# A change to a kernel

A Trainium2 kernel in raw Bass for eight cores. Each change is traced through the code before it is run; then its result is given, and at the end why.

## The inputs

From the reference program:

~~~python
kernel_name = 'mk_xattn_ffn_d4_seqx_r8_328d9b'
~~~

The reference program's inputs, by name, type and shape, before any split over the cores:

~~~text
x: float32 [32, 64, 128]
ctx_1024: float32 [32, 64, 128]
mask_BxS2_if0: int32 [32, 64]
L0_xattn_Wq: float32 [128, 128]
L0_xattn_bq: float32 [128]
L0_xattn_Wk: float32 [128, 128]
L0_xattn_bk: float32 [128]
L0_xattn_Wv: float32 [128, 128]
L0_xattn_bv: float32 [128]
L0_xattn_Wo: float32 [128, 128]
L0_xattn_bo: float32 [128]
L0_ffn_U1: float32 [128, 32]
L0_ffn_V1: float32 [32, 512]
L0_ffn_b1: float32 [512]
L0_ffn_U2: float32 [512, 32]
L0_ffn_V2: float32 [32, 128]
L0_ffn_b2: float32 [128]
L1_xattn_W_ih: float32 [512, 256]
L1_xattn_W_hh: float32 [512, 128]
L1_xattn_b_ih: float32 [512]
L1_xattn_b_hh: float32 [512]
L1_xattn_Wq: float32 [128, 128]
L1_xattn_Wout: float32 [128, 256]
L1_xattn_b_out: float32 [128]
L1_ffn_up: float32 [8, 256, 128]
L1_ffn_gate: float32 [8, 256, 128]
L1_ffn_down: float32 [8, 128, 256]
L1_ffn_router: float32 [8, 128]
L1_ffn_w_up_s: float32 [256, 128]
L1_ffn_w_gate_s: float32 [256, 128]
L1_ffn_w_down_s: float32 [128, 256]
L2_xattn_igate_kernel: float32 [384, 4]
L2_xattn_igate_bias: float32 [4]
L2_xattn_fgate_kernel: float32 [384, 4]
L2_xattn_fgate_bias: float32 [4]
L2_xattn_outnorm_scale: float32 [128]
L2_ffn_w1: float32 [512, 128]
L2_ffn_conv_w: float32 [512, 1, 3]
L2_ffn_conv_b: float32 [512]
L2_ffn_w2: float32 [128, 512]
L3_xattn_Wk: float32 [128, 128]
L3_xattn_bk: float32 [128]
L3_xattn_Wv: float32 [128, 128]
L3_xattn_bv: float32 [128]
L3_xattn_Wq: float32 [128, 128]
L3_xattn_bq: float32 [128]
L3_xattn_Woff: float32 [80, 128]
L3_xattn_boff: float32 [80]
L3_xattn_Wo: float32 [128, 128]
L3_xattn_bo: float32 [128]
L3_ffn_Wr: float32 [128, 8]
L3_ffn_rb: float32 [8]
L3_ffn_W1: float32 [8, 128, 256]
L3_ffn_W2: float32 [8, 256, 128]
L3_ffn_W3: float32 [8, 128, 256]
L3_ffn_Ws1: float32 [128, 256]
L3_ffn_Ws2: float32 [256, 128]
L3_ffn_Ws3: float32 [128, 256]
~~~

## The kernel

This version passes the check below. Parts that the changes do not touch are left out, as marked.

~~~python
import numpy as np
import concourse.bass as bass
import concourse.mybir as mybir
from concourse.bass_utils import run_bass_kernel_spmd
from contextlib import ExitStack
F32 = mybir.dt.float32
BF16 = mybir.dt.bfloat16
I32 = mybir.dt.int32
ALU = mybir.AluOpType
ACT = mybir.ActivationFunctionType
AX = mybir.AxisListType
NCORES = 8
B_ALL, T, D = 32, 64, 128
B = B_ALL // NCORES
TOK = B * T
LN_EPS, HEAD_EPS = 1e-5, 1e-6
GE = "sem-ge"
MAGIC = 1.5 * 2.0 ** 23
BIG = 1e30
SPLIT = T // 2
# ... lines 21 to 23 left out
NB = B * SPLIT
E, HID = 8, 256
KH = HID // 128
FF, RANK = 512, 32
FB = FF // 128
# ... lines 29 to 31 left out
HEADS, HD, NK = 16, 8, 5
HH = HEADS // 2
PTS = HEADS * NK
PAIRS = B // 2
def spread(ap, axis, n):
    shape = list(ap.shape)
    return ap.unsqueeze(axis).broadcast_to(shape[:axis] + [n] + shape[axis:])
def cut(i, n):
    return slice(i * n, i * n + n)
PACKS = {
    "first": [("ident", 128, 128), ("centre", 128, 128), ("mean", 128, 128), ("x", 128, TOK), ("cT", 128, TOK)],
    "attn": [("wq", 128, R * 32), ("wk", 128, R * 32), ("wv", 128, R * 32), ("wo", 128, 4 * 128),
             ("bq", 128, R), ("bk", 128, R), ("bv", 128, R), ("bo", 128, 1)],
    "ffn": [("u1", 128, RANK), ("v1", RANK, FF), ("u2", 128, FB * RANK), ("v2", RANK, D), ("b1", 128, FB), ("b2", 128, 1)],
    "lstm": [("w_x", 128, 512), ("w_a", 128, 512), ("w_h", 128, 512), ("l_wq", 128, 128), ("wout_c", 128, 128),
             ("wout_h", 128, 128), ("b_out", 128, 32), ("b_ih", 128, 512), ("b_hh", 128, 512), ("rowmask", 2, 4 * 32),
             ("colmask", 2, T + 1), ("rowsel", 128, B)],
    "moe1": [("router1", 128, E), ("up1", 128, E * HID), ("gate1", 128, E * HID), ("down1", 128, E * HID),
             ("up1s", 128, HID), ("gate1s", 128, HID), ("down1s", 128, HID), ("rank", 128, E)],
    "mid": [("gw", 128, 3 * 2 * NH), ("gb", 128, 2 * NH), ("scale", 128, 1), ("headmean", 128, 128), ("headcentre", 128, 128),
            ("heads", 128, NH), ("tri", 128, 128), ("causal", 128, 128), ("pick128", NH, NH * 128), ("pick32", NH, 128),
# ... lines 53 to 60 stand in the diff
PIECES = {"mid": 4, "moe1": 8, "moe2": 8}
PICK_PARTS = 3
def build(nc, w, mask, out):
    ctx = ExitStack()
    with ctx:
        def sb(name, shape, dt=F32):
            return ctx.enter_context(nc.sbuf_tensor(name, shape, dt))
        def sem(name):
            return ctx.enter_context(nc.semaphore(name))
        ps = ctx.enter_context(nc.psum_tensor("ps", [128, 8, 512], F32))
        v, loaded = {}, {}
        tiles = {}
        for pack, parts in PACKS.items():
            tiles[pack] = sb("pack_" + pack, [128, sum(c for _, _, c in parts)])
            loaded[pack] = sem("loaded_" + pack)
# ... lines 76 to 80 left out
        mask_loaded = sem("mask_loaded")
        out_stored = sem("out_stored")
# ... lines 83 to 87 left out
        cT = v["cT"]
        ident = v["ident"]
        eps_ln, eps_head = sb("eps_ln", [128, 1]), sb("eps_head", [128, 1])
        consts_ready = sem("consts_ready")
        x_done = sem("x_done")
# ... lines 93 to 95 left out
        v_step, p_step = sem("v_step"), sem("p_step")
        counts = {"v": 0, "p": 0}
        def begin(ins):
            counts["v"] += 1
            ins.then_inc(v_step, 1)
        def end(ins):
            return ins.wait_op(v_step, counts["v"], GE)
        def step(ins):
            begin(end(ins))
        def pstep(pool, ins):
            counts["p"] += 1
            ins.then_inc(p_step, 1)
            pool.wait_ge(p_step, counts["p"])
        LNB = 3
        ln_q, ln_r = sb("ln_q", [128, TOK]), sb("ln_r", [128, TOK])
        ln_centred, ln_squared, ln_var, ln_std, ln_done = [sem("ln_" + s) for s in ("centred", "squared", "var", "std", "done")]
        def ln_index(c, which):
            return 5 + 5 * c + which
        def ln_tensor(pe, h, n, src, cols, centre="centre", mean="mean", alone=False):
            nc.tensor.matmul(ps[:, LNB, 0:cols], v[centre], src, start=True, stop=True).then_inc(ln_centred, 1)
# ... lines 116 to 118 left out
            nc.tensor.matmul(ps[:, LNB, 256:256 + cols], v[mean], ln_q[:, 0:cols], start=True, stop=True).wait_op(ln_squared, n + 1, GE).then_inc(ln_var, 1)
# ... lines 120 to 138 left out
        HAT = NK * HH * T
        shared = sb("shared", [128, 3 * HAT])
# ... lines 141 to 253 left out
        def a1_values(dve, h):
            if h >= 1:
                dve.wait_ge(a1_attended, h)
            for r in range(2):
                half = slice(64 * r, 64 * r + 64)
# ... lines 259 to 264 left out
        def a1_add(dve, part):
# ... lines 266 to 269 left out
            for j in range(B):
                ins = nc.vector.scalar_tensor_tensor(xs[:, j], y[:, j], v["bo"], xs[:, j], ALU.add, ALU.add)
# ... lines 272 to 329 left out
        def f2_scalar(act, at, part):
# ... lines 331 to 334 left out
            for k in range(FB):
                nc.scalar.activation(f2_h[:, k, 0:n], ps[:, 3 + k, 0:n], ACT.Gelu_apprx_tanh,
                                     bias=v["b1"][:, k:k + 1]).wait_op(f2_h_ready, FB * part + k + 1, GE).then_inc(f2_gelu_ready, 1)
# ... lines 338 to 436 left out
        GATES, SC = (0, 1), 2
# ... lines 438 to 463 left out
        L_TOTAL, FILL, FILL_BEFORE, FILL_AFTER = 72, 384, 4, 5
        def l_gpsimd(pool):
# ... lines 466 to 479 left out
            for k in range(3):
# ... lines 481 to 483 left out
                ins = nc.gpsimd.memset(l_ones16[row, :], 1.0)
# ... lines 485 to 489 left out
        def l_pre_tensor(pe):
            have(pe, "lstm")
            nc.tensor.matmul(ps[:, SC, 0:TOK], v["l_wq"], cT, start=True, stop=True).then_inc(l_pre_ready, 1)
            for k in range(2):
                for b in range(B):
                    keys = cT[:, T * b + 32 * k:T * b + 32 * k + 32]
# ... lines 496 to 512 left out
        total = ps[:, SC, L_TOTAL:L_TOTAL + 1]
# ... lines 514 to 522 left out
        def l_fill(count):
            for _ in range(count):
                nc.tensor.matmul(ps[:, SC, 128:128 + FILL], l_fill16[:, 0:128], l_fill16[:, 0:FILL], start=True, stop=True)
# ... lines 526 to 604 left out
        mx_ident = sb("mx_ident", [128, 128], BF16)
# ... lines 606 to 617 left out
        def mx_picks_gpsimd(pool):
# ... lines 619 to 621 left out
            rows = PICK_PARTS * E
# ... lines 623 to 633 left out
        def mx_tensor(pe, h, c, second):
# ... lines 635 to 647 left out
            def weight(kind, e, k):
# ... lines 649 to 651 left out
            def turn():
# ... lines 653 to 708 left out
        def mx_vector(dve, h, c, second, route):
# ... lines 710 to 726 left out
            def product(i):
                if i >= 2:
                    dve.wait_ge(mx_down, 9 * n + i - 1)
                th = mx_th[i % 2][:, 0:KH * cols]
                nc.vector.scalar_tensor_tensor(th, th, 1.0, ps[:, GATE_BANK[i % 2], 0:KH * cols], ALU.add,
                                               ALU.mult).wait_op(mx_tanh_ready, 9 * n + i + 1, GE).then_inc(mx_product, 1)
                dve.wait_ge(mx_product, 9 * n + i + 1)
                nc.vector.tensor_tensor(mx_hid[i % 2][:, 0:KH * cols], th, ps[:, up_bank[i % ahead], 0:KH * cols], ALU.mult).wait_op(mx_up_ready, 9 * n + i + 1, GE).then_inc(mx_hid_ready, 1)
# ... lines 735 to 760 left out
        def mx_scalar(act, h, c, second):
# ... lines 762 to 764 left out
            for i in range(len(ITEMS)):
# ... lines 766 to 768 left out
                nc.scalar.activation(mx_th[i % 2][:, 0:KH * cols], ps[:, GATE_BANK[i % 2], 0:KH * cols], ACT.Tanh,
                                     scale=0.5).wait_op(mx_gate_ready, 9 * n + i + 1, GE).then_inc(mx_tanh_ready, 1)
# ... lines 771 to 785 left out
        def m8_route(h, dve, logits, tiles_, size, n):
# ... lines 787 to 807 left out
            for part in range(PICK_PARTS):
                mine = mx_wtok[0:size, 0:tiles_, cut(part, E)]
                ins = nc.vector.tensor_copy(mine, here(m_w))
# ... lines 811 to 896 left out
        def l5_vector(dve, h0, c):
# ... lines 898 to 915 left out
            for i in range(PAIRS):
                e = l5_e[i][:, :, 0:nq]
                yield h0 + 4 + i
                begin(nc.vector.tensor_tensor(e, ps[:, 6 + i, 0:NH * nq].rearrange("p (h s) -> p h s", h=NH), spread(l5_g[:, i, :], 2, nq), ALU.add).wait_op(l5_mb, 2 * c + i + 1, GE))
                end(nc.vector.tensor_tensor(e.rearrange("p h (b t) -> p h b t", b=2), e.rearrange("p h (b t) -> p h b t", b=2), spread(causal, 1, NH), ALU.min)).then_inc(l5_log, 1)
# ... lines 921 to 932 left out
            end(nc.vector.tensor_tensor(l5_h[:, 0:cols], ps[:, 6, 0:cols], n, ALU.mult)).then_inc(l5_h_ready, 1)
        def l5_scalar(act, h0, c):
# ... lines 935 to 940 left out
            nc.scalar.activation(fa, f, ACT.Abs).wait_op(l5_gcopied, c + 1, GE).then_inc(l5_abs, 1)
            nc.scalar.activation(fa, fa, ACT.Exp, scale=-1.0).wait_op(l5_abs, 3 * c + 1, GE).then_inc(l5_abs, 1)
            nc.scalar.activation(fa, fa, ACT.Ln, bias=1.0).wait_op(l5_abs, 3 * c + 2, GE).then_inc(l5_abs, 1)
            for i in range(PAIRS):
                e = l5_e[i][:, :, 0:nq]
                yield h0 + 5 + i
                nc.scalar.activation(e, e, ACT.Exp).wait_op(l5_log, 2 * c + i + 1, GE).then_inc(l5_d, 1)
            nc.scalar.activation(l5_en[:, 0:cols], ps[:, LNB, 0:cols], ACT.Exp, scale=-1.0).wait_op(l5_fmb, c + 1, GE).then_inc(l5_en_ready, 1)
            yield h0 + 7
            nc.scalar.activation(l5_n[:, 0:cols], ps[:, 6, 256:256 + cols], ACT.Abs).wait_op(l5_sums, 2 * c + 2, GE).then_inc(l5_abs_ready, 1)
        hn = sb("hn", [128, PAIRS * QA])
        def l5_add_vector(dve, c):
            a0, a1 = RANGE_A[c]
            xs = x_bt[:, :, a0:a1]
            nc.vector.scalar_tensor_tensor(xs, hn[:, 0:B * (a1 - a0)].rearrange("p (b t) -> p b t", b=B), v["scale"], xs, ALU.mult, ALU.add).wait_op(ln_done, ln_index(c, 2) + 1, GE).then_inc(x_done, 1)
# ... lines 956 to 958 left out
        b6_abs, b6_mean, b6_wscale = [sb("b6_" + k, [128, 2]) for k in ("abs", "mean", "wscale")]
        b6_ones = sb("b6_ones", [128, 128])
# ... lines 961 to 965 left out
        (b6_wstep, b6_wsum, b6_w_ready, b6_padded, b6_x_turned, b6_xq_ready, b6_xq_turned, b6_xqt_ready, b6_up, b6_u_ready, b6_mid, b6_conv, b6_tanh, b6_silu,
         b6_h_turned, b6_hq_ready, b6_hq_turned, b6_hqt_ready, b6_out) = [sem("b6_" + s) for s in (
             "wstep", "wsum", "w_ready", "padded", "x_turned", "xq_ready", "xq_turned", "xqt_ready", "up", "u_ready", "mid", "conv", "tanh", "silu",
             "h_turned", "hq_ready", "hq_turned", "hqt_ready", "out")]
        def b6_setup_gpsimd(pool):
            nc.gpsimd.memset(b6_u[:, :, :, :], 0.0).then_inc(b6_padded, 1)
            nc.gpsimd.memset(b6_ones[:, :], 1.0).then_inc(b6_padded, 1)
        def b6_weight_sums(dve):
            have(dve, "mid")
            for k in range(2):
                nc.vector.tensor_reduce(b6_abs[:, k:k + 1], b6_w[k], AX.X, ALU.add, apply_absolute_value=True).then_inc(b6_wstep, 1)
# ... lines 977 to 983 stand in the diff
            for k in range(2):
                yield at + 1 + 3 * k
                step(nc.vector.tensor_scalar(b6_w[k], b6_w[k], b6_wscale[:, k:k + 1], MAGIC, ALU.mult, ALU.add))
                yield at + 2 + 3 * k
                step(nc.vector.tensor_scalar(b6_w[k], b6_w[k], MAGIC, 1.0, ALU.subtract, ALU.min))
                yield at + 3 + 3 * k
                end(nc.vector.tensor_scalar(b6_w[k], b6_w[k], -1.0, b6_mean[:, k:k + 1], ALU.max, ALU.mult)).then_inc(b6_w_ready, 1)
        def quantise(c, turned, m, dst, src, size, groups, least, back):
            amax, scale, worth = [t[m][0:size, 0:groups] for t in (b6_amax, b6_scale, b6_back)]
            begin(nc.vector.tensor_reduce(amax, src, AX.X, ALU.max, apply_absolute_value=True).wait_op(turned, c + 1, GE))
# ... lines 994 to 997 left out
            for j in range(groups):
                step(nc.vector.tensor_scalar(dst[:, j], src[:, j], scale[:, j:j + 1], MAGIC, ALU.mult, ALU.add))
                ins = nc.vector.tensor_scalar(dst[:, j], dst[:, j], MAGIC, worth[:, j:j + 1], ALU.subtract, ALU.mult)
# ... lines 1001 to 1003 left out
        def b6_tensor(pe, h, c):
# ... lines 1005 to 1007 left out
            pe.wait_ge(ln_done, ln_index(c, 3) + 1)
# ... lines 1009 to 1037 left out
        def b6_vector(dve, h6, c):
# ... lines 1039 to 1044 left out
            for k in range(FB):
# ... lines 1046 to 1048 left out
                begin(nc.vector.scalar_tensor_tensor(y, b6_u[:, k, :, r0:r1], taps[:, k, 0:1], y, ALU.mult, ALU.add).wait_op(b6_mid, FB * c + k + 1, GE))
                end(nc.vector.scalar_tensor_tensor(y, b6_u[:, k, :, r0 + 2:r1 + 2], taps[:, k, 2:3], y, ALU.mult, ALU.add)).then_inc(b6_conv, 1)
# ... lines 1051 to 1057 left out
            nc.vector.tensor_tensor(xs, ps[:, 6, 0:NB].rearrange("p (b t) -> p b t", b=B), xs, ALU.add).wait_op(b6_out, c + 1, GE).then_inc(x_done, 1)
        def b6_scalar(act, h, c):
# ... lines 1060 to 1063 left out
            nc.scalar.copy(b6_xqt[:, 0:cols], ps[:, 5, 0:cols]).wait_op(b6_xq_turned, c + 1, GE).then_inc(b6_xqt_ready, 1)
            yield h + 2
            act.wait_ge(b6_padded, 1)
            for k in range(FB):
                nc.scalar.copy(b6_u[:, k, :, a0 + 1:a1 + 1], ps[:, 6 + k // 2, cut(k % 2, cols)].rearrange("p (b t) -> p b t", b=B)).wait_op(b6_up, FB * c + 2 * (k // 2) + 2, GE).then_inc(b6_u_ready, 1)
            yield h + 3
            for k in range(FB):
                nc.scalar.activation(b6_h[:, k, :].rearrange("p (b t) -> p b t", b=B), b6_u[:, k, :, r0 + 1:r1 + 1], ACT.Identity,
                                     scale=taps[:, k, 1:2], bias=v["cb"][:, k:k + 1]).wait_op(b6_u_ready, FB * c + k + 1, GE).then_inc(b6_mid, 1)
            yield h + 5
# ... lines 1074 to 1295 stand in the diff
        ALL, WIDE, LAST = (0, 1, 2), (0, 2), (2,)
# ... lines 1297 to 1303 stand in the diff
                SLOTS.append(next(s for s in range(SLOTS[-1] + 1, SLOTS[-1] + 4) if s % 3 in thirds))
        def later_tensor(pe, c):
            a0, a1, na = width(c, False)
            r0, r1, _ = width(c, True)
            def norm(stage, which, src, cols, *weights):
# ... lines 1309 to 1313 left out
                yield from ln_tensor(pe, AT[stage], ln_index(c, which), src, cols, *weights)
# ... lines 1315 to 1323 left out
            yield from b6_tensor(pe, AT["ffn6"], c)
# ... lines 1325 to 1355 left out
            yield from d7_tensor(pe, AT["attn7"], c)
        def last_tensor(pe):
            yield AT["norm8"]
            pe.wait_ge(x_done, done(1, 6))
            pe.wait_ge(d7_added, 2)
            yield from ln_tensor(pe, AT["norm8"], LN_MIX8, x, TOK, alone=True)
# ... lines 1362 to 1433 left out
        def _(pool):
            a1_zero_gpsimd(pool)
            l_gpsimd(pool)
            for h in ROUNDS[1]:
                a1_normalise(nc.gpsimd, h)
            b6_setup_gpsimd(pool)
# ... lines 1440 to 1447 stand in the diff
            drain(ln_tensor(pe, 0, 0, x, TOK))
            have(pe, "attn")
            a1_project(pe, A1_ORDER.index(A1_K))
            pe.wait_ge(ln_done, 1)
            a1_project(pe, A1_ORDER.index(A1_Q))
# ... lines 1453 to 1456 left out
            pe.wait_ge(ln_done, 3)
            l_gates_x(0).then_inc(l_gates_ready, 1)
            rest, meanwhile, pending = in_thirds((early_tensor(pe, 1), early_slot), (prepare_tensor(pe), early_slot), (later_tensor(pe, 0), later_slot))
            for t in range(T):
                if t + 1 == RANGE_0[1][0]:
                    pe.wait_ge(ln_done, 5)
# ... lines 1463 to 1468 left out
        def _(dve):
# ... lines 1470 to 1481 left out
            drain(d7_vector(dve, AT["attn7"], 1))
            drain(last_vector(dve))
        @block.scalar
        def _(act):
            act.wait_ge(consts_ready, 2)
            drain(ln_scalar(act, 0, 0, TOK, eps_ln))
# ... lines 1488 to 1493 left out
            drain(d7_scalar(act, AT["attn7"], 1))
            drain(last_scalar(act))
def constants():
    eye = np.eye(128, dtype=np.float32)
    head = np.kron(np.eye(NH, dtype=np.float32), np.ones((DH, DH), np.float32))
    tri = np.kron(np.eye(2, dtype=np.float32), np.triu(np.ones((T, T), np.float32)))
    rowmask = np.ones((2, 4, 32), np.float32)
# ... lines 1501 to 1503 left out
    colmask = np.zeros((2, T + 1), np.float32)
    colmask[0, :T], colmask[1, T] = -BIG, -BIG
    rowsel = np.zeros((128, B), np.float32)
    for j in range(B):
        rowsel[32 * j + j, j] = 1
# ... lines 1509 to 1518 stand in the diff
        "rank": np.tile(np.arange(E, 0, -1, dtype=np.float32), (128, 1)),
        "headmean": head / np.float32(DH), "headcentre": eye - head / np.float32(DH), "heads": head[:, ::DH],
        "tri": tri, "causal": (tri - 1) * np.float32(BIG), "reset": reset,
# ... lines 1522 to 1531 stand in the diff
    rows = lambda n: np.broadcast_to(a[n].reshape(1, -1), (128, a[n].size))
    o = {}
    for k in "qkv":
        wide = np.zeros((128, R, 32), np.float32)
        wide[:, :, :DR] = a["L0_xattn_W" + k].T.reshape(128, R, DR)
        o["w" + k] = wide.reshape(128, -1)
        tall = np.zeros((B, 32, R), np.float32)
        tall[:, :DR] = a["L0_xattn_b" + k].reshape(R, DR).T
        o["b" + k] = tall.reshape(128, R)
    wo = np.zeros((4, 32, 4, 128), np.float32)
# ... lines 1542 to 1567 left out
    o["router2"], o["rb"] = a["L3_ffn_Wr"], rows("L3_ffn_rb")
    gate = np.concatenate([a["L2_xattn_igate_kernel"], a["L2_xattn_fgate_kernel"]], 1)
    o["gw"] = gate.reshape(3, 128, 2 * NH).transpose(1, 0, 2).reshape(128, -1)
    o["gb"] = np.concatenate([rows("L2_xattn_igate_bias"), rows("L2_xattn_fgate_bias")], 1)
    o["scale"] = col("L2_xattn_outnorm_scale")
    o["w1"] = a["L2_ffn_w1"].T
    o["w2"] = a["L2_ffn_w2"].T.reshape(FB, 128, 128).transpose(1, 0, 2).reshape(128, -1)
    o["taps"] = a["L2_ffn_conv_w"].reshape(FB, 128, 3).transpose(1, 0, 2).reshape(128, -1)
# ... lines 1576 to 1583 stand in the diff
    at = 0
    for name, rows, columns in parts:
        whole[:rows, at:at + columns] = values[name]
        at += columns
    return whole
def build_program():
# ... lines 1590 to 1592 left out
    out = nc.dram_tensor("out_x", (D, TOK), F32, kind="ExternalOutput").ap()
    build(nc, w, mask, out)
    return nc
def kernel(**inputs):
    a = {n: np.asarray(t) for n, t in inputs.items()}
    shared = constants() | laid_out(a)
    maps = []
    kept = {n: pack(PACKS[n], shared) for n in PACKS if n not in ("first", "mid")}
    for core in range(NCORES):
        mine = slice(B * core, B * core + B)
# ... lines 1603 to 1613 left out
~~~

## The check

Each version is built for the chip and then run in the instruction-level simulator with its race detector on. The run must end, and the outputs must be finite and agree with the reference within bounds. A version can fail by a data race, a semaphore race, a deadlock, NaN or inf, wrong values, a read of memory that it has not written, or a refusal by the build. The simulator fills memory that was never written with NaN and refuses most reads of bytes that still belong to an earlier tile. The race detector takes semaphore waits and drains, with what follows from them, as order. Queue order serves between TensorE's matmuls and transposes, except in the row-tile case below; on another engine it does not order a compute instruction's write after an earlier compute instruction's read, whatever the distance. It also counts as data races, when nothing orders them, two engines on one PSUM bank and 32-partition quadrant, reads included; two matmuls from different row tiles of one tiling mode into one bank and quadrant; and two Pool instructions in which different Q7 cores both read or both write the same 16 partitions, the cores being counted from each operand's start partition. A wait on an engine's compute instruction covers its earlier compute instructions. Most reads of SBUF or PSUM bytes last written under another tensor's name are refused, padding included.

## Change 1, to the kernel above

~~~diff
--- before.py
+++ after.py
@@ -53,8 +53,8 @@
             ("reset", NH, TOK), ("ctok", 128, PAIRS * D),
             ("w1", 128, FF), ("w2", 128, FF), ("taps", 128, FB * 3), ("cb", 128, FB),
             ("k_w", 128, 128), ("v_w", 128, 128), ("q_w", 128, 128), ("off_w", 128, PTS), ("o_w", 128, 128),
-            ("k_b", 128, 1), ("v_b", 128, D), ("q_b", 128, 1), ("o_b", 128, 1), ("off_b", 128, PTS),
-            ("ref", 128, PTS), ("keys", 128, T), ("loc", 128, 2), ("kmask", 128, 4), ("vmask", 128, 2 * 4)],
+            ("k_b", 128, D), ("v_b", 128, D), ("q_b", 128, 1), ("q_row", 128, D), ("o_b", 128, 1), ("off_b", 128, PTS),
+            ("ref", 128, PTS), ("minus_key", 128, 1), ("loc", 128, 2)],
     "moe2": [("router2", 128, E), ("rb", 128, E), ("up2", 128, E * HID), ("gate2", 128, E * HID), ("down2", 128, E * HID),
              ("up2s", 128, HID), ("gate2s", 128, HID), ("down2s", 128, HID)],
 }
@@ -977,7 +977,7 @@
         def b6_weight_means(pe):
             pe.wait_ge(b6_wstep, 2)
             pe.wait_ge(b6_padded, 2)
-            nc.tensor.matmul(ps[:, 7, 500:502], b6_ones[:, :], b6_abs[:, :], start=True, stop=True).wait_op(d7_kt_ready, 1, GE).then_inc(b6_wsum, 1)
+            nc.tensor.matmul(ps[:, 7, 500:502], b6_ones[:, :], b6_abs[:, :], start=True, stop=True).wait_op(d7_kr_ready, 1, GE).then_inc(b6_wsum, 1)
         def b6_weights(dve, at):
             begin(nc.vector.tensor_scalar(b6_mean[:, :], ps[:, 7, 500:502], 1.0 / (D * FF), 1e-5, ALU.mult, ALU.max).wait_op(b6_wsum, 1, GE))
             step(nc.vector.reciprocal(b6_wscale[:, :], b6_mean[:, :]))
@@ -1074,222 +1074,192 @@
             nc.scalar.activation(b6_th[:, :], b6_h[:, :, :].rearrange("p k n -> p (k n)"), ACT.Tanh, scale=0.5).wait_op(b6_conv, FB * (c + 1), GE).then_inc(b6_tanh, 1)
             yield h + 7
             nc.scalar.copy(b6_hqt[:, :], ps[:, 5, :]).wait_op(b6_hq_turned, c + 1, GE).then_inc(b6_hqt_ready, 1)
+        BLOCKS = HH // 2
+        CHUNK = BLOCKS * NB
+        ROWS = PICK_PARTS * NK * HH
         d7_xn = sb("d7_xn", [128, NB])
         d7_q = sb("d7_q", [128, NB])
-        d7_kt = sb("d7_kt", [128, TOK])
-        d7_kb = sb("d7_kb", [128, B, 4, T])
-        d7_vr = sb("d7_vr", [128, B, D])
-        d7_vb = sb("d7_vb", [128, B, 4, 2, 32])
+        d7_qt = sb("d7_qt", [128, D])
+        d7_kr, d7_vr = sb("d7_kr", [128, B, D]), sb("d7_vr", [128, B, D])
+        d7_kvb = sb("d7_kvb", [128, B, HEADS // 2, 2, 2, HD])
+        d7_fold = sb("d7_fold", [ROWS, NK * HH])
+        d7_sel = sb("d7_sel", [ROWS, NK, HH, T], BF16)
+        d7_parts = sb("d7_parts", [128, 2, PICK_PARTS, NK * HH], BF16)
+        d7_ixt = sb("d7_ixt", [ROWS, 2 * NB], BF16)
         d7_maskf = sb("d7_maskf", [128, T])
         d7_len, d7_linv = sb("d7_len", [128, 1]), sb("d7_linv", [128, 1])
+        d7_base = [sb(f"d7_base{k}", [128, PTS]) for k in range(2)]
         d7_ix, d7_y, d7_r = [sb("d7_" + k, [128, PTS]) for k in ("ix", "y", "r")]
-        d7_hat = [shared[:, cut(k, HAT)].rearrange("p (n m) -> p n m", m=T) for k in range(2)]
-        d7_prod = shared[:, cut(2, HAT)].rearrange("p (n m) -> p n m", m=T)
-        d7_at = [sb(f"d7_at{k}", [128, 4 * NB]) for k in range(2)]
-        d7_ctx = sb("d7_ctx", [128, NB])
+        d7_hat = [shared[:, cut(k, CHUNK)] for k in range(2 * NK)]
+        d7_prod = sb("d7_prod", [128, NK * HH * HD])
+        d7_v = [sb(f"d7_v{k}", [128, NK * HH * HD]) for k in range(2)]
+        d7_ctok, d7_ctx = sb("d7_ctok", [128, D]), sb("d7_ctx", [128, NB])
         d7_sc, d7_mx, d7_sum, d7_rcp = [[sb(f"d7_{k}{i}", [128, n]) for i in range(2)] for k, n in (("sc", NK * HH), ("mx", HH), ("sum", HH), ("rcp", HH))]
-        (d7_kv, d7_kt_ready, d7_vr_ready, d7_kb_ready, d7_vb_ready, d7_len_ready, d7_qp, d7_q_ready, d7_off, d7_ix_ready, d7_scored, d7_first_hat, d7_share, d7_abs, d7_hat_ready, d7_prod_ready,
-         d7_shift, d7_exp, d7_att, d7_w, d7_w_last, d7_summed, d7_at_copied, d7_attended, d7_ctx_copied, d7_out) = [sem("d7_" + s) for s in (
-             "kv", "kt_ready", "vr_ready", "kb_ready", "vb_ready", "len_ready", "qp", "q_ready", "off", "ix_ready", "scored", "first_hat", "share", "abs", "hat_ready", "prod_ready",
-             "shift", "exp", "att", "w", "w_last", "summed", "at_copied", "attended", "ctx_copied", "out")]
-        POINTS = [(0, 2), (2, NK)]
-        W_AT = 13
-        D7_MISC, D7_Q, D7_OFF, D7_CTX, D7_OUT = 2, 0, 128, 256, 384
-        d7_added, d7_half = sem("d7_added"), sem("d7_half")
+        (d7_kv, d7_kr_ready, d7_vr_ready, d7_zeroed, d7_table, d7_sel_ready, d7_qp, d7_q_ready, d7_off, d7_parts_ready, d7_turned, d7_ixt_ready, d7_spread, d7_abs, d7_hat_ready,
+         d7_sampled, d7_v_copied, d7_scored, d7_shift, d7_exp, d7_ctx_ready, d7_ctx_turned, d7_ctx_copied, d7_out, d7_added, d7_qt_ready) = [sem("d7_" + s) for s in (
+             "kv", "kr_ready", "vr_ready", "zeroed", "table", "sel_ready", "qp", "q_ready", "off", "parts_ready", "turned", "ixt_ready", "spread", "abs", "hat_ready",
+             "sampled", "v_copied", "scored", "shift", "exp", "ctx_ready", "ctx_turned", "ctx_copied", "out", "added", "qt_ready")]
+        D7_MISC, D7_SAMPLES, D7_OFF, D7_TURN, D7_OUT = 0, 1, NB, 2 * NB, NB
+        SPREAD_BANKS = ((D7_MISC, D7_MISC), (D7_MISC, LNB))
+        SAMPLES = ps[:, D7_SAMPLES:D7_SAMPLES + 2, :].rearrange("p a b -> p (a b)")[:, 0:NK * BLOCKS * 32].rearrange("p (n s d) -> p n s d", s=2, d=HD)
+        def d7_chunk(k, hh):
+            return 4 + k + 6 * hh
         def d7_pre_tensor(pe, at):
-            nc.tensor.matmul(ps[:, 4, 0:TOK], v["k_w"], cT, start=True, stop=True).then_inc(d7_kv, 1)
-            for b in range(B):
-                yield at + 1 + b // 2
-                for dup in range(2):
-                    mm = nc.tensor.matmul(ps[64 * dup:64 * dup + 64, LNB, cut(b, D)], cT[:, cut(b, T)], v["v_w"], start=True, stop=True)
-            mm.then_inc(d7_kv, 1)
+            for bank, weight in ((4, "k_w"), (LNB, "v_w")):
+                for b in range(B):
+                    if bank == LNB:
+                        yield at + 1 + b // 2
+                    for dup in range(2):
+                        mm = nc.tensor.matmul(ps[64 * dup:64 * dup + 64, bank, cut(b, D)], cT[:, cut(b, T)], v[weight], start=True, stop=True)
+                mm.then_inc(d7_kv, 1)
         def d7_pre_vector(dve, at):
-            nc.vector.tensor_scalar(d7_kt[:, :], ps[:, 4, 0:TOK], v["k_b"], None, ALU.add).wait_op(d7_kv, 1, GE).then_inc(d7_kt_ready, 1)
+            nc.vector.tensor_tensor(d7_kr[:, :, :], ps[:, 4, :].rearrange("p (b d) -> p b d", b=B), spread(v["k_b"], 1, B), ALU.add).wait_op(d7_kv, 1, GE).then_inc(d7_kr_ready, 1)
             yield at + 2
             nc.vector.tensor_tensor(d7_vr[:, :, :], ps[:, LNB, :].rearrange("p (b d) -> p b d", b=B), spread(v["v_b"], 1, B), ALU.add).wait_op(d7_kv, 2, GE).then_inc(d7_vr_ready, 1)
             begin(nc.vector.tensor_copy(d7_maskf[:, :], mask_rows[:, :]).wait_op(mask_loaded, 16, GE))
             step(nc.vector.tensor_reduce(d7_len[:, :], d7_maskf[:, :], AX.X, ALU.add))
             step(nc.vector.tensor_scalar(d7_len[:, :], d7_len[:, :], -1.0, float(T - 1), ALU.mult, ALU.add))
             step(nc.vector.reciprocal(d7_linv[:, :], d7_len[:, :]))
+            step(nc.vector.tensor_tensor(d7_base[1][:, :], v["off_b"], v["ref"], ALU.add))
+            step(nc.vector.tensor_scalar(d7_base[0][:, :], d7_base[1][:, :], v["loc"][:, 0:1], None, ALU.add))
+            step(nc.vector.tensor_scalar(d7_base[1][:, :], d7_base[1][:, :], v["loc"][:, 1:2], None, ALU.add))
+        D7_TABLE = 2 * 2
         def d7_setup_gpsimd(pool):
-            pool.wait_ge(d7_kt_ready, 1)
-            for b in range(B):
-                nc.gpsimd.tensor_tensor(d7_kb[:, b], spread(d7_kt[:, cut(b, T)], 1, 4), spread(v["kmask"], 2, T), ALU.mult).then_inc(d7_kb_ready, 1)
-            pool.wait_ge(d7_vr_ready, 1)
-            vmask = v["vmask"].rearrange("p (j h) -> p j h", j=2)
-            for b in range(B):
-                for jj in range(2):
-                    nc.gpsimd.tensor_tensor(d7_vb[:, b, :, jj, :].rearrange("p x (h d) -> p x h d", h=4), d7_vr[:, b, :].rearrange("p (x h d) -> p x h d", x=4, h=4),
-                                            spread(spread(vmask[:, jj, :], 1, 4), 3, HD), ALU.mult).then_inc(d7_vb_ready, 1)
+            pstep(pool, nc.gpsimd.tensor_copy(d7_fold[:, :], ident[0:ROWS, cut(0, NK * HH)]))
+            for part in range(1, PICK_PARTS):
+                pstep(pool, nc.gpsimd.tensor_tensor(d7_fold[:, :], d7_fold[:, :], ident[0:ROWS, cut(part, NK * HH)], ALU.add))
+            for k in range(NK):
+                nc.gpsimd.tensor_copy(d7_sel[:, k, :, :], spread(d7_fold[:, k:NK * HH:NK], 2, T)).then_inc(d7_sel_ready, 1)
+            nc.gpsimd.memset(d7_kvb[:, :, :, :, :, :], 0.0).then_inc(d7_zeroed, 1)
+            pool.wait_ge(d7_zeroed, 1)
+            for s, (rows, ready) in enumerate(((d7_kr, d7_kr_ready), (d7_vr, d7_vr_ready))):
+                pool.wait_ge(ready, 1)
+                for g in range(2):
+                    half = slice(T * g, T * g + T)
+                    nc.gpsimd.tensor_scalar(d7_kvb[half, :, :, g, s, :], rows[half].rearrange("p b (x g d) -> p b x g d", g=2, d=HD)[:, :, :, g, :],
+                                            -0.5, None, ALU.mult).then_inc(d7_table, 1)
         def d7_tensor(pe, h, c):
             if c == 0:
                 pe.wait_ge(l_y_ready, T)
-            nc.tensor.matmul(ps[:, D7_MISC, D7_Q:D7_Q + NB], v["q_w"], d7_xn[:, :], start=True, stop=True).wait_op(ln_done, ln_index(c, 4) + 1, GE).then_inc(d7_qp, 1)
+            else:
+                pe.wait_ge(d7_added, 1)
+            nc.tensor.matmul(ps[:, D7_MISC, 0:NB], v["q_w"], d7_xn[:, :], start=True, stop=True).wait_op(ln_done, ln_index(c, 4) + 1, GE)
+            nc.tensor.matmul(ps[:, D7_SAMPLES, 0:D], d7_xn[:, :], v["q_w"], start=True, stop=True).then_inc(d7_qp, 1)
             yield h + 1
             nc.tensor.matmul(ps[:, D7_MISC, D7_OFF:D7_OFF + PTS], d7_q[:, :], v["off_w"], start=True, stop=True).wait_op(d7_q_ready, c + 1, GE).then_inc(d7_off, 1)
-            pe.wait_ge(d7_kb_ready, B)
-            for turn in range(B):
-                yield h + 1 + turn
-                if turn == 2:
-                    pe.wait_ge(d7_half, c + 1)
-                for n in range(4):
-                    xx = 2 * (n % 2) + turn // 2
-                    b = (n % 2 + n // 2 + 2 * (turn % 2)) % B
-                    part = slice(32 * xx, 32 * xx + 32)
-                    mm = nc.tensor.matmul(ps[32 * b:32 * b + 32, xx // 2, cut(xx % 2, 4 * T)], d7_q[part, cut(b, SPLIT)],
-                                          d7_kb[part, b, :, :].rearrange("p a b -> p (a b)"), start=True, stop=True)
-                if turn == 1:
-                    mm.then_inc(d7_half, 1)
-            mm.then_inc(d7_scored, 1)
-            pe.wait_ge(d7_vb_ready, 2 * B)
-            def attend(hh):
-                pe.wait_ge(d7_at_copied, 2 * c + hh + 1)
-                for b in range(B):
-                    for jj in range(2):
-                        for y in range(2):
-                            xx = 2 * hh + y
-                            col = NB * (2 * y + jj) + SPLIT * b
-                            mm = nc.tensor.matmul(ps[32 * xx:32 * xx + 32, D7_MISC, D7_CTX + SPLIT * b:D7_CTX + SPLIT * b + SPLIT], d7_vb[:, b, xx, jj, :], d7_at[hh][:, col:col + SPLIT], start=jj == 0, stop=jj == 1)
-                mm.then_inc(d7_attended, 1)
-            if c == 1:
-                pe.wait_ge(d7_att, 2 * c + 1)
-                l_fill(14)
+            yield h + 3
+            pe.wait_ge(d7_parts_ready, c + 1)
             for hh in range(2):
+                mm = nc.tensor.matmul(ps[0:ROWS, D7_MISC, D7_TURN + NB * hh:D7_TURN + NB * hh + NB], d7_parts[:, hh].rearrange("p a b -> p (a b)"), mx_ident[:, :],
+                                      start=True, stop=True)
+            mm.then_inc(d7_turned, 1)
+            def sample(hh, k):
                 u = 2 * c + hh
-                for turn, pr in enumerate((2, 3, 0, 1) if c == hh == 1 else range(4)):
-                    yield h + W_AT + 4 * hh + turn
-                    if pr % 2 == 0:
-                        if c == hh == 1 and pr == 2:
-                            pe.wait_ge(d7_w_last, 1)
-                        else:
-                            pe.wait_ge(d7_w, min(2 * u + pr // 2 + 1, 7))
-                    for k in range(NK):
-                        at = HH * k + 2 * pr
-                        mm = nc.tensor.matmul(ps[:, hh, cut(pr, NB)], d7_hat[hh][:, at:at + 2, :].rearrange("p a b -> p (a b)"), ident, start=k == 0, stop=k == NK - 1)
-                mm.then_inc(d7_summed, 1)
-                if c == 0:
-                    yield h + W_AT + 4 + 4 * hh
-                    attend(hh)
-            if c == 1:
-                attend(0)
-                attend(1)
-            yield h + W_AT + 9
+                if k == 0:
+                    pe.wait_ge(d7_table, D7_TABLE)
+                    pe.wait_ge(d7_qt_ready, c + 1)
+                    if u > 0:
+                        pe.wait_ge(d7_scored, u)
+                        pe.wait_ge(d7_v_copied, u)
+                pe.wait_ge(d7_hat_ready, 5 * u + k + 1)
+                for y in range(BLOCKS):
+                    n = BLOCKS * k + y
+                    for b in range(B):
+                        mm = nc.tensor.matmul(ps[32 * b:32 * b + 32, D7_SAMPLES + n // 16, cut(n % 16, 32)], d7_hat[NK * hh + k][:, NB * y + SPLIT * b:NB * y + SPLIT * b + SPLIT],
+                                              d7_kvb[:, b, BLOCKS * hh + y].rearrange("p g s d -> p (g s d)"), start=True, stop=True)
+                if k == NK - 1:
+                    mm.then_inc(d7_sampled, 1)
+            pe.wait_ge(d7_sel_ready, NK)
+            for hh in range(2):
+                for k in range(NK):
+                    yield h + d7_chunk(k, hh)
+                    n = NK * hh + k
+                    q = 2 * NK * c + n
+                    if n == 0:
+                        pe.wait_ge(d7_ixt_ready, c + 1)
+                    elif c == 0:
+                        pe.wait_ge(d7_abs, q)
+                    elif n >= 2:
+                        pe.wait_ge(d7_abs, q - 1)
+                    for y in range(BLOCKS):
+                        mm = nc.tensor.matmul(ps[:, SPREAD_BANKS[c][n % 2], cut(y, NB)], d7_sel[:, k, 2 * y:2 * y + 2, :].rearrange("p a b -> p (a b)"), d7_ixt[:, cut(hh, NB)],
+                                              start=True, stop=True)
+                    mm.then_inc(d7_spread, 1)
+                    if k > 0:
+                        sample(hh, k - 1)
+                yield h + d7_chunk(NK, hh)
+                sample(hh, NK - 1)
+            yield h + d7_chunk(NK, 1) + 2
+            pe.wait_ge(d7_ctx_ready, 2 * c + 2)
+            nc.tensor.transpose(ps[:, D7_MISC, 0:NB], d7_ctok[:, :], ident).then_inc(d7_ctx_turned, 1)
+            yield h + d7_chunk(NK, 1) + 3
             nc.tensor.matmul(ps[:, D7_MISC, D7_OUT:D7_OUT + NB], v["o_w"], d7_ctx[:, :], start=True, stop=True).wait_op(d7_ctx_copied, c + 1, GE).then_inc(d7_out, 1)
-        def distances(engine, hh, g):
-            first, end = POINTS[g]
-            points = d7_ix[:, NK * HH * hh:NK * HH * hh + NK * HH].rearrange("p (h k) -> p k h", k=NK)[:, first:end, :]
-            return engine.tensor_tensor(d7_hat[hh][:, :, :].rearrange("p (k h) m -> p k h m", k=NK)[:, first:end, :, :], spread(points, 3, T),
-                                        spread(spread(v["keys"], 1, HH), 1, end - first), ALU.subtract)
-        def weigh_points(engine, hh, part):
-            some = slice(HH // 2 * part, HH // 2 * part + HH // 2)
-            hat = d7_hat[hh][:, :, :].rearrange("p (k h) m -> p k h m", k=NK)[:, :, some, :]
-            return engine.tensor_tensor(hat, hat, spread(d7_sc[hh][:, :].rearrange("p (k h) -> p k h", k=NK)[:, :, some], 3, T), ALU.mult)
         def d7_vector(dve, h, c):
             yield h + 1
             ix, y, r = d7_ix[:, :], d7_y[:, :], d7_r[:, :]
             length, inverse = d7_len[:, :], d7_linv[:, :]
-            begin(nc.vector.tensor_tensor(ix, ps[:, D7_MISC, D7_OFF:D7_OFF + PTS], v["off_b"], ALU.add).wait_op(d7_off, c + 1, GE))
-            step(nc.vector.tensor_tensor(ix, ix, v["ref"], ALU.add))
-            step(nc.vector.tensor_scalar(ix, ix, v["loc"][:, c:c + 1], None, ALU.add))
+            nc.vector.tensor_tensor(d7_qt[:, :], ps[:, D7_SAMPLES, 0:D], v["q_row"], ALU.add).wait_op(d7_qp, c + 1, GE).then_inc(d7_qt_ready, 1)
+            begin(nc.vector.tensor_tensor(ix, ps[:, D7_MISC, D7_OFF:D7_OFF + PTS], d7_base[c][:, :], ALU.add).wait_op(d7_off, c + 1, GE))
             step(nc.vector.tensor_scalar(y, ix, inverse, MAGIC, ALU.mult, ALU.add))
             step(nc.vector.tensor_scalar(y, y, MAGIC, length, ALU.subtract, ALU.mult))
             step(nc.vector.tensor_tensor(r, ix, y, ALU.subtract))
             yield h + 2
             step(nc.vector.tensor_scalar(y, r, inverse, 0.0, ALU.mult, ALU.is_lt))
             step(nc.vector.scalar_tensor_tensor(r, y, length, r, ALU.mult, ALU.add))
-            step(nc.vector.tensor_scalar(r, r, 1.0 / (T - 1), 2.0, ALU.mult, ALU.mult))
-            step(nc.vector.tensor_scalar(r, r, -1.0, 1.0, ALU.add, ALU.add))
-            step(nc.vector.tensor_scalar(r, r, float(T), -1.0, ALU.mult, ALU.add))
-            end(nc.vector.tensor_scalar(ix, r, 0.5, None, ALU.mult)).then_inc(d7_ix_ready, 1)
-            dve.wait_ge(d7_ix_ready, c + 1)
-            if c == 1:
-                dve.wait_ge(d7_summed, 1)
-                begin(distances(nc.vector, 0, 0))
-                hat = d7_hat[0][:, HH * POINTS[0][0]:HH * POINTS[0][1], :].rearrange("p a b -> p (a b)")
-                step(nc.vector.scalar_tensor_tensor(hat, hat, -1.0, hat, ALU.mult, ALU.min))
-                end(nc.vector.tensor_scalar(hat, hat, 1.0, 0.0, ALU.add, ALU.max)).then_inc(d7_first_hat, 1)
-            def product(hh, g):
-                q, (first, end) = 4 * c + 2 * hh + g, POINTS[g]
-                some = slice(HH * first, HH * end)
-                if g == 0:
-                    dve.wait_ge(d7_scored, c + 1)
-                ready, count = (d7_first_hat, 1) if q == 4 else (d7_hat_ready, q + 1 - c)
-                nc.vector.tensor_tensor(d7_prod[:, some, :].rearrange("p (k x h) m -> p k x (h m)", k=end - first, x=2),
-                                        d7_hat[hh][:, some, :].rearrange("p (k x h) m -> p k x (h m)", k=end - first, x=2),
-                                        spread(ps[:, hh, :].rearrange("p (x m) -> p x m", x=2), 1, end - first),
-                                        ALU.mult).wait_op(ready, count, GE).then_inc(d7_prod_ready, 1)
-            def total(hh, g):
-                q, (first, end) = 4 * c + 2 * hh + g, POINTS[g]
-                some = slice(HH * first, HH * end)
-                begin(nc.vector.tensor_reduce(d7_sc[hh][:, some], d7_prod[:, some, :], AX.X, ALU.add).wait_op(d7_prod_ready, q + 1, GE))
-            def shift(hh):
+            step(nc.vector.tensor_scalar(ix, r, float(T) / (T - 1), -0.5, ALU.mult, ALU.add))
+            halves = d7_ix[:, :].rearrange("p (a b) -> p a b", a=2)
+            for part in range(PICK_PARTS):
+                mine = d7_parts[:, :, part, :]
+                ins = nc.vector.tensor_copy(mine, halves)
+                if part < PICK_PARTS - 1:
+                    step(ins)
+                    step(nc.vector.tensor_tensor(halves, halves, mine, ALU.subtract))
+            end(ins).then_inc(d7_parts_ready, 1)
+            for hh in range(2):
+                u = 2 * c + hh
+                for k in range(NK):
+                    yield h + d7_chunk(k, hh)
+                    hat = d7_hat[NK * hh + k]
+                    nc.vector.tensor_scalar(hat, hat, -1.0, 0.0, ALU.add, ALU.min).wait_op(d7_abs, NK * u + k + 1, GE).then_inc(d7_hat_ready, 1)
+                yield h + d7_chunk(NK, hh)
+                dve.wait_ge(d7_qt_ready, c + 1)
+                prod = d7_prod[:, :].rearrange("p (k m) -> p k m", k=NK)
                 sc = d7_sc[hh][:, :].rearrange("p (k h) -> p k h", k=NK)
-                step(nc.vector.tensor_reduce(d7_mx[hh][:, :], d7_sc[hh][:, :].rearrange("p (k h) -> p h k", k=NK), AX.X, ALU.max))
+                sc_last = d7_sc[hh][:, :].rearrange("p (k h) -> p h k", k=NK)
+                nc.vector.tensor_tensor(d7_prod[:, :].rearrange("p (k h d) -> p k h d", k=NK, h=HH), SAMPLES[:, :, 0, :].rearrange("p (k h) d -> p k h d", k=NK),
+                                        spread(d7_qt[:, cut(hh, HH * HD)].rearrange("p (h d) -> p h d", h=HH), 1, NK), ALU.mult).wait_op(d7_sampled, u + 1, GE).then_inc(d7_scored, 1)
+                dve.wait_ge(d7_scored, u + 1)
+                begin(nc.vector.tensor_reduce(d7_sc[hh][:, :], d7_prod[:, :].rearrange("p (n d) -> p n d", d=HD), AX.X, ALU.add))
+                step(nc.vector.tensor_reduce(d7_mx[hh][:, :], sc_last, AX.X, ALU.max))
                 end(nc.vector.tensor_tensor(sc, sc, spread(d7_mx[hh][:, :], 1, NK), ALU.subtract)).then_inc(d7_shift, 1)
-            def softmax(hh):
-                u = 2 * c + hh
-                sc = d7_sc[hh][:, :].rearrange("p (k h) -> p k h", k=NK)
-                begin(nc.vector.tensor_reduce(d7_sum[hh][:, :], d7_sc[hh][:, :].rearrange("p (k h) -> p h k", k=NK), AX.X, ALU.add).wait_op(d7_exp, u + 1, GE))
+                yield h + d7_chunk(NK, hh) + 1
+                begin(nc.vector.tensor_reduce(d7_sum[hh][:, :], sc_last, AX.X, ALU.add).wait_op(d7_exp, u + 1, GE))
                 step(nc.vector.reciprocal(d7_rcp[hh][:, :], d7_sum[hh][:, :]))
-                end(nc.vector.scalar_tensor_tensor(sc, sc, 0.5, spread(d7_rcp[hh][:, :], 1, NK), ALU.mult, ALU.mult)).then_inc(d7_att, 1)
-            for hh in range(2):
-                yield h + 7 + 4 * hh
-                product(hh, 0)
-                if c == hh == 1:
-                    softmax(0)
-                yield h + 8 + 4 * hh
-                total(hh, 0)
-                yield h + 9 + 4 * hh
-                product(hh, 1)
-                yield h + 10 + 4 * hh
-                total(hh, 1)
-                shift(hh)
-                yield h + 11 + 4 * hh
-                if c == 0 or hh == 1:
-                    softmax(hh)
-            if c == 1:
-                dve.wait_ge(d7_att, 2 * c + 2)
-                weigh_points(nc.vector, 1, 1).then_inc(d7_w_last, 1)
-            yield h + W_AT + 9
+                step(nc.vector.tensor_tensor(sc, sc, spread(d7_rcp[hh][:, :], 1, NK), ALU.mult))
+                dve.wait_ge(d7_v_copied, u + 1)
+                step(nc.vector.tensor_tensor(d7_prod[:, :].rearrange("p (n d) -> p n d", d=HD), d7_v[hh][:, :].rearrange("p (n d) -> p n d", d=HD), spread(d7_sc[hh][:, :], 2, HD), ALU.mult))
+                end(nc.vector.tensor_reduce(d7_ctok[:, cut(hh, HH * HD)], prod.rearrange("p k m -> p m k"), AX.X, ALU.add)).then_inc(d7_ctx_ready, 1)
+            yield h + d7_chunk(NK, 1) + 4
             dve.wait_ge(d7_out, c + 1)
             r0, r1 = RANGE_B[c]
             xs = x_bt[:, :, r0:r1]
             nc.vector.scalar_tensor_tensor(xs, ps[:, D7_MISC, D7_OUT:D7_OUT + NB].rearrange("p (b t) -> p b t", b=B), v["o_b"], xs, ALU.add, ALU.add).then_inc(d7_added, 1)
         def d7_scalar(act, h, c):
             yield h
-            nc.scalar.activation(d7_q[:, :], ps[:, D7_MISC, D7_Q:D7_Q + NB], ACT.Identity, bias=v["q_b"]).wait_op(d7_qp, c + 1, GE).then_inc(d7_q_ready, 1)
-            for hh in range(2):
-                for g, (first, end) in enumerate(POINTS):
-                    q = 4 * c + 2 * hh + g
-                    buffer = d7_hat[hh][:, HH * first:HH * end, :].rearrange("p a b -> p (a b)")
-                    if q == 4:
-                        continue
-                    yield h + 4 + 4 * hh + 2 * g
-                    act.wait_ge(d7_share, q + 1 - c)
-                    nc.scalar.activation(buffer, buffer, ACT.Abs).then_inc(d7_abs, 1)
-                    yield h + 5 + 4 * hh + 2 * g
-                    nc.scalar.activation(buffer, buffer, ACT.Relu, scale=-1.0, bias=1.0).wait_op(d7_abs, q + 1 - c, GE).then_inc(d7_hat_ready, 1)
-                if hh == 1:
-                    for k in range(2):
-                        yield h + 11 + 4 * k
-                        nc.scalar.activation(d7_sc[k][:, :], d7_sc[k][:, :], ACT.Exp, scale=0.5 * HD ** -0.5).wait_op(d7_shift, 2 * c + k + 1, GE).then_inc(d7_exp, 1)
+            nc.scalar.activation(d7_q[:, :], ps[:, D7_MISC, 0:NB], ACT.Identity, bias=v["q_b"]).wait_op(d7_qp, c + 1, GE).then_inc(d7_q_ready, 1)
+            yield h + 3
+            nc.scalar.copy(d7_ixt[:, :], ps[0:ROWS, D7_MISC, D7_TURN:D7_TURN + 2 * NB]).wait_op(d7_turned, c + 1, GE).then_inc(d7_ixt_ready, 1)
             for hh in range(2):
                 u = 2 * c + hh
-                yield h + W_AT + 3 + 4 * hh
-                nc.scalar.copy(d7_at[hh][:, :], ps[:, hh, :]).wait_op(d7_summed, u + 1, GE).then_inc(d7_at_copied, 1)
-            yield h + W_AT + 8
-            nc.scalar.copy(d7_ctx[:, :], ps[:, D7_MISC, D7_CTX:D7_CTX + NB]).wait_op(d7_attended, 2 * c + 2, GE).then_inc(d7_ctx_copied, 1)
-        def d7_gpsimd(pool, c):
-            pool.wait_ge(d7_ix_ready, c + 1)
-            for hh in range(2):
-                if c == 1:
-                    pool.wait_ge(d7_summed, hh + 1)
-                for g in range(1 if c == 1 and hh == 0 else 0, 2):
-                    distances(nc.gpsimd, hh, g).then_inc(d7_share, 1)
-            for hh in range(2):
-                pool.wait_ge(d7_att, 2 * c + hh + 1)
-                for part in range(1 if c == hh == 1 else 2):
-                    weigh_points(nc.gpsimd, hh, part).then_inc(d7_w, 1)
+                for k in range(NK):
+                    yield h + d7_chunk(k, hh)
+                    n = NK * hh + k
+                    nc.scalar.activation(d7_hat[n], ps[:, SPREAD_BANKS[c][n % 2], :], ACT.Abs, bias=v["minus_key"]).wait_op(d7_spread, 2 * NK * c + n + 1, GE).then_inc(d7_abs, 1)
+                yield h + d7_chunk(NK, hh)
+                nc.scalar.copy(d7_v[hh][:, :].rearrange("p (n d) -> p n d", d=HD), SAMPLES[:, :, 1, :]).wait_op(d7_scored, u + 1, GE).then_inc(d7_v_copied, 1)
+                nc.scalar.activation(d7_sc[hh][:, :], d7_sc[hh][:, :], ACT.Exp, scale=HD ** -0.5).wait_op(d7_shift, u + 1, GE).then_inc(d7_exp, 1)
+            yield h + d7_chunk(NK, 1) + 2
+            nc.scalar.copy(d7_ctx[:, :], ps[:, D7_MISC, 0:NB]).wait_op(d7_ctx_turned, c + 1, GE).then_inc(d7_ctx_copied, 1)
         def width(c, second):
             r0, r1 = (RANGE_B if second else RANGE_A)[c]
             return r0, r1, B * (r1 - r0)
@@ -1297,7 +1267,7 @@
         NORM, AT = 2, {}
         SLOTS = [0]
         for stage, units, thirds in (("norm4", NORM, ALL), ("mix4", len(ITEMS) + 3, LAST), ("norm5", NORM, ALL), ("lstm5", 8, LAST), ("heads5", NORM, ALL),
-                                     ("norm6", NORM, ALL), ("ffn6", 9, WIDE), ("norm7", NORM, ALL), ("attn7", W_AT + 10, ALL), ("norm8", NORM, ALL),
+                                     ("norm6", NORM, ALL), ("ffn6", 9, WIDE), ("norm7", NORM, ALL), ("attn7", 20, ALL), ("norm8", NORM, ALL),
                                      ("route8", ROUTE, ALL), ("mix8", len(ITEMS) + 2, WIDE)):
             AT[stage] = len(SLOTS)
             for _ in range(units):
@@ -1440,8 +1410,6 @@
             l5_setup_gpsimd(pool)
             mx_picks_gpsimd(pool)
             d7_setup_gpsimd(pool)
-            for c in range(2):
-                d7_gpsimd(pool, c)
         @block.tensor
         def _(pe):
             have(pe, "first")
@@ -1509,10 +1477,6 @@
     reset = np.zeros((NH, TOK), np.float32)
     reset[:, ::T] = -BIG
     time = np.tile(np.arange(SPLIT, dtype=np.float32), B)
-    vmask = np.zeros((128, 2, 4), np.float32)
-    for j in range(2):
-        for dup in range(2):
-            vmask[64 * dup:64 * dup + 64, j, 2 * j + dup] = 1
     return {
         "ident": eye, "centre": eye - np.float32(1 / D), "mean": np.full((128, 128), 1 / D, np.float32),
         "rowmask": rowmask.reshape(2, -1), "colmask": colmask, "rowsel": rowsel,
@@ -1522,10 +1486,8 @@
         "pick128": np.kron(np.eye(NH, dtype=np.float32), np.ones((1, 128), np.float32)),
         "pick32": np.kron(np.eye(NH, dtype=np.float32), np.ones((1, DH), np.float32)),
         "ref": np.tile(np.arange(-NK // 2, NK + -NK // 2, dtype=np.float32), (128, HEADS)),
-        "keys": np.tile(np.arange(T, dtype=np.float32), (128, 1)),
+        "minus_key": -np.tile(np.arange(T, dtype=np.float32), 2)[:, None],
         "loc": np.stack([time, time + SPLIT], 1),
-        "kmask": np.tile(np.kron(np.eye(4, dtype=np.float32), np.ones((HD, 1), np.float32)), (4, 1)),
-        "vmask": vmask.reshape(128, -1),
     }
 def laid_out(a):
     col = lambda n: a[n].reshape(-1, 128).T
@@ -1576,8 +1538,8 @@
     o["cb"] = col("L2_ffn_conv_b")
     for k, n in (("k_w", "Wk"), ("v_w", "Wv"), ("q_w", "Wq"), ("off_w", "Woff"), ("o_w", "Wo")):
         o[k] = a["L3_xattn_" + n].T
-    o["k_b"], o["q_b"], o["o_b"] = col("L3_xattn_bk"), col("L3_xattn_bq"), col("L3_xattn_bo")
-    o["v_b"], o["off_b"] = rows("L3_xattn_bv"), rows("L3_xattn_boff")
+    o["q_b"], o["o_b"] = col("L3_xattn_bq"), col("L3_xattn_bo")
+    o["k_b"], o["v_b"], o["q_row"], o["off_b"] = rows("L3_xattn_bk"), rows("L3_xattn_bv"), rows("L3_xattn_bq"), rows("L3_xattn_boff")
     return o
 def pack(parts, values):
     whole = np.zeros((128, sum(c for _, _, c in parts)), np.float32)
~~~

### Trace

1. The diff in order.
- Pack "mid": `k_b` 1→128, new `q_row` 128, `keys` 64 → `minus_key` 1, `kmask` and `vmask` gone.
- `b6_weight_means` waits on `d7_kr_ready`.
- d7 buffers, semaphores and banks: MISC 0, samples 1 and 2, spread on 0 or 0/`LNB`.
- `d7_pre_tensor`, `d7_pre_vector`, `d7_setup_gpsimd`, `d7_tensor`, `d7_vector`, `d7_scalar` rewritten; `d7_gpsimd` and its calls removed.
- attn7 gets 20 units.
- Host constants and biases follow.

2. Sizes. B=4, T=64, NB=128, TOK=256, HH=8, NK=5, BLOCKS=4, CHUNK=512, ROWS=120. `shared` has 3·2560=7680 columns; ten chunks take 5120. Pack "mid" changes by 127+128−63−12=+180 columns, divisible by its 4 pieces. SBUF: 3328 floats go, about 4480 come, plus 180: some 5.3 KB more per partition. The total cannot be formed from the printed lines.

3. Table. K and V projections: `ps[64*dup:64*dup+64, bank, cut(b, D)]`, 4·128=512 columns, one bank each; `d7_kv` reaches 1 after bank 4 and 2 after `LNB`. The `k_b` row broadcast matches `[128,B,D]`, and the host now supplies `rows(...bk)`. Pool zeroes `d7_kvb`, waits `d7_zeroed`, then writes four parts; `d7_table` ends at 4 = `D7_TABLE`. Could two Q7 cores write the same partitions? The memset gives partition 64 to core 4, and the g=1 scalar gives it to core 0, but the wait on `d7_zeroed` orders them. The g=0 and g=1 writes touch disjoint partitions, and s=0/s=1 for one g use the same cores. Closed.

4. Pool operands. `d7_fold` is chained by `pstep`; `k:40:5` gives eight columns h·5+k. `d7_sel_ready` reaches 5, the count PE waits for. Every operand is SBUF. The memset names six dims, yet the tensor is contiguous and can be one run. Whether pool has waited for pack "first" lies in unprinted lines.

5. Index arithmetic. The old chain gives ((2r/63 −1+1)·64−1)·0.5 = r·64/63 −0.5; the new one is the same. Three bf16 parts, row = 40·part + 5h + k; fold has ones at exactly those rows. The turn matmul [128,120]ᵀ × identity gives 120×128 per half in columns 256..511 of bank 0. A bf16 product with the identity is exact, so the bf16 copy `d7_ixt` is too.

6. Spread. lhsT `[120, (2,64)]`, out partition = 64·dup+key, columns = tokens. Abs with bias −key, then min(|·|−1,0) = −hat. The table carries −0.5, so products carry +0.5. The old 0.5 on scores and weights has left the Exp scale and the softmax. Signs and factors agree.

7. Sample. For n=4k+y, out is bank 1+n//16, columns 32·(n%16). First n=0: bank 1 column 0. Middle n=15: bank 1 column 480. Last n=19: bank 2 column 96. The flat offset is 32n throughout; SAMPLES index 2n+g = 8k+2y+g = 8k+head, matching `(k h)`. Partitions 32b..32b+31 are tokens of batch b, as in `d7_qt` = xnᵀ·q_w plus row bias. Each matmul is its own start group, so cleared bits harm nothing; column tiles in one bank are permitted by the Trainium skill on PSUM, and all share the full row tile.

8. Bank 0 for c=0. Q write → ACT read (`d7_qp`) → offset write (`d7_q_ready`) → DVE read (`d7_off`) → turn write (`d7_parts_ready`) → ACT read → spread 0 (`d7_ixt_ready`). Spread n=1 waits `d7_abs` 1, n=9 waits 9, so every ACT read ends before PE writes again. Transpose waits `d7_ctx_ready` 2, downstream of all ten Abs. Output write waits `d7_ctx_copied`; DVE reads after `d7_out`. For c=1, `d7_added` 1 precedes the first write.

9. Banks for c=1. n=1 writes `LNB` with no Abs wait. Does a LayerNorm reader remain? The Q matmul waited `ln_done` for norm7, downstream of those reads. n=2 waits `d7_abs` 11, the Abs of n=0; n=9 waits 18, the Abs of n=7. Both sides alternate correctly.

10. Banks 1 and 2. DVE reads `d7_qt` from bank 1; sample k=0 waits `d7_qt_ready`. DVE's product reads SAMPLES, and ACT's copy waits `d7_scored`, so the two readers never meet. The next u waits both `d7_scored` u and `d7_v_copied` u. At c=1 the Q-row write into bank 1 is covered by `d7_added` 1, since DVE had waited for `d7_v_copied` 2.

11. DVE write after read on `d7_prod`: the u=1 product overwrites what the u=0 context reduce read, with no direct wait. It waits `d7_sampled` 2; PE waited for `d7_hat_ready` 6..10 first, incremented by DVE instructions issued after that reduce. A wait on a compute instruction covers its engine's earlier compute instructions, so it closes. `d7_sc`, `d7_mx` and `d7_qt` close through the same chain or `d7_scored`. ACT's rewrite of `d7_v` at c=1 follows `d7_scored` 3.

12. Hats. Hat n is written by ACT, reduced in place by DVE (`d7_abs` 5u+k+1), read by PE (`d7_hat_ready` 5u+k+1). At c=1 ACT waits `d7_spread` 11, a PE instruction after all c=0 samples. Earlier users of `shared` precede `l_y_ready` T, which PE waited for.

13. Deadlock? Slots: PE 1,3,4..8,9,10..14,15,17,18; DVE 1,2,4..9,10,10..14,15,16,19; ACT 0,3,4..9,10..15,17. All are monotone with maximum 19 of 20 units. Slot 9: PE sample 4 → DVE product → ACT copy; DVE shift → ACT Exp; DVE sum in slot 10. No backward wait. Pool setup waits for `d7_kr_ready` and `d7_vr_ready`, which DVE issues without needing the table. The removed pool loop takes its semaphores with it.

14. Step discipline. `end(ins)` for part 2 waits for the last subtraction; `d7_base[1]` is overwritten only after base[0]'s read is stepped. Operands of the product have three free dims and one PSUM input; legal. The b6 matmul waits for a semaphore that reaches 1.

15. Nothing printed fails. The riskiest new access is the u=1 overwrite of `d7_prod`, closed by `.wait_op(d7_sampled, u + 1, GE)` behind `pe.wait_ge(d7_hat_ready, 5 * u + k + 1)`. What stays open is the SBUF total, pool's wait for pack "first" and banks 0 to 2 against hidden c=1 stages; the set of banks for c=0 is unchanged. A pass is forecast.

Verdict before the run: it passes the check (chance of passing: 75 in 100).

### Result

The version passed the check.

## Why change 1 passed

A near version failed with a data race:

~~~text
PsumBankConflict: PSUM bank conflict (core 0): Activation READ(ps) and the earlier DVE READ(ps) both use PSUM bank 1, partitions 0-31, and nothing orders them: the earlier instruction is DVE instruction #937 and engine Activation is only synchronized with DVE instructions through #936.
Prior Instruction I-5913 : DVE TensorTensor wait:S[d7_sampled]>=1 out=[dt.float32@d7_prod_set:[[320, 128], [1, 320]]] in=[dt.float32@ps_set+512:[[4096, 128], [16, 40], [1, 8]], dt.float32@d7_qt_set:[[128, 128], [0, 5], [1, 64]]] op=AluOpType.mult  update:S[d7_scored]++1
[cut]
~~~

From that version to this one:

~~~diff
--- before.py
+++ after.py
@@ -1257,5 +1257,5 @@
                     nc.scalar.activation(d7_hat[n], ps[:, SPREAD_BANKS[c][n % 2], :], ACT.Abs, bias=v["minus_key"]).wait_op(d7_spread, 2 * NK * c + n + 1, GE).then_inc(d7_abs, 1)
                 yield h + d7_chunk(NK, hh)
-                nc.scalar.copy(d7_v[hh][:, :].rearrange("p (n d) -> p n d", d=HD), SAMPLES[:, :, 1, :]).wait_op(d7_sampled, u + 1, GE).then_inc(d7_v_copied, 1)
+                nc.scalar.copy(d7_v[hh][:, :].rearrange("p (n d) -> p n d", d=HD), SAMPLES[:, :, 1, :]).wait_op(d7_scored, u + 1, GE).then_inc(d7_v_copied, 1)
                 nc.scalar.activation(d7_sc[hh][:, :], d7_sc[hh][:, :], ACT.Exp, scale=HD ** -0.5).wait_op(d7_shift, u + 1, GE).then_inc(d7_exp, 1)
             yield h + d7_chunk(NK, 1) + 2
~~~

The easiest place to break is the pair of readers of `SAMPLES` in PSUM banks 1 and 2. DVE's product reads `SAMPLES[:, :, 0, :]` after `d7_sampled` and increments `d7_scored`. ACT's copy into `d7_v` reads `SAMPLES[:, :, 1, :]`, other columns of the same banks and partitions.

In this version the copy carries `.wait_op(d7_scored, u + 1, GE)`, so it starts only after that product. The near version had `d7_sampled` there. Both readers then started from the same PE count, and nothing ordered them.

The near version's message reports exactly that at bank 1, partitions 0-31. The prior DVE TensorTensor waits `d7_sampled>=1` and increments `d7_scored`, so it is the product of u=0. ACT was synchronized only through #936, one short of #937. The Activation instruction itself is cut from the message, but this copy reads bank 1, its wait is the only line that differs, and the version with the changed wait passed.

The deciding rule is that two engines may not use one bank and quadrant unordered, even for two reads. The check and the message state it. The Trainium skill's PSUM page agrees and measured ScalarE-read with VectorE-read collisions on trn2.

PE's next samples wait for both `d7_scored` and `d7_v_copied`, and the c=1 write of q rows into bank 1 waits for `d7_added`.

The trace in hindsight. The forecast was right. Step 10 decided it: "ACT's copy waits `d7_scored`, so the two readers never meet" is the exact order that the near version lacked. Step 15 ranked the `d7_prod` overwrite as riskiest instead; its closure through `d7_hat_ready` 6..10 and `d7_sampled` 2 also holds on recount.



Step 2 could form no SBUF total, step 4 left the wait for pack "first" open, and steps 9, 12 and 15 leaned on unprinted LayerNorm waits, earlier users of `shared` and hidden c=1 stages. The pass settles these for the checker; the chip was not run.

To carry over. When a change gives two engines different columns of one PSUM bank and quadrant, check that waits or drains order one reader after the other, directly or through another engine's waits, because a shared wait on the producing matmul orders neither against the other.
